# A change to a kernel

A Trainium2 kernel in raw Bass for eight cores. Each change is traced through the code before it is run; then its result is given, and at the end why.

## The inputs

From the reference program:

~~~python
kernel_name = 'mk_seq_preln_d1_jaxref_1024_35d2e1'
def setup_inputs(seed: int = 0):
    np.random.seed(seed)
    _w = jnp.asarray
    def _L0_attn_setup():
        import jax, jax.numpy as jnp
        import numpy as np
        EMBED = 1024
        N_HEAD = 16
        HEAD_DIM = EMBED // N_HEAD
        key = jax.random.key(seed)
        ks = jax.random.split(key, 9)
        def xavier(k, shape, fan_in, fan_out):
            bound = float(np.sqrt(6.0 / (fan_in + fan_out)))
            return jax.random.uniform(k, shape, jnp.float32, -bound, bound)
        x = jax.random.normal(ks[0], (4, 2048, EMBED), jnp.float32)
        wq = xavier(ks[1], (N_HEAD, EMBED, HEAD_DIM), EMBED, HEAD_DIM)
        wk = xavier(ks[2], (N_HEAD, EMBED, HEAD_DIM), EMBED, HEAD_DIM)
        wv = xavier(ks[3], (N_HEAD, EMBED, HEAD_DIM), EMBED, HEAD_DIM)
        bq = jnp.zeros((N_HEAD, 1, HEAD_DIM), jnp.float32)
        bk = jnp.zeros((N_HEAD, 1, HEAD_DIM), jnp.float32)
        bv = jnp.zeros((N_HEAD, 1, HEAD_DIM), jnp.float32)
        bnd = 1.0 / float(np.sqrt(EMBED))
        wo = jax.random.uniform(ks[4], (EMBED, EMBED), jnp.float32, -bnd, bnd)
        bo = jax.random.uniform(ks[5], (EMBED,), jnp.float32, -bnd, bnd)
        return {'x': x, 'wq': wq, 'bq': bq, 'wk': wk, 'bk': bk, 'wv': wv, 'bv': bv, 'wo': wo, 'bo': bo}
    _L0_attn_in = _L0_attn_setup()
    def _L0_ffn_setup():
        import jax, jax.numpy as jnp
        import numpy as np
        D_IN, D_HID = (1024, 4096)
        def _ternary(key, shape):
            return jax.random.randint(key, shape, -1, 2).astype(jnp.float32)
        def _tlin(x, w, s):
            return jnp.einsum('bsi,oi->bso', x, w) * s
        key = jax.random.key(seed)
        ks = jax.random.split(key, 12)
        inv = lambda fan: 1.0 / np.sqrt(fan).astype(np.float32)
        return {'x': jax.random.normal(ks[0], (4, 2048, D_IN), dtype=jnp.float32), 'w1_w': _ternary(ks[1], (D_HID, D_IN)), 'w1_s': jax.random.uniform(ks[2], (D_HID,), dtype=jnp.float32) * inv(D_IN), 'w2_w': _ternary(ks[3], (D_HID, D_IN)), 'w2_s': jax.random.uniform(ks[4], (D_HID,), dtype=jnp.float32) * inv(D_IN), 'h1_w': _ternary(ks[5], (D_HID, D_HID)), 'h1_s': jax.random.uniform(ks[6], (D_HID,), dtype=jnp.float32) * inv(D_HID), 'h2_w': _ternary(ks[7], (D_HID, D_HID)), 'h2_s': jax.random.uniform(ks[8], (D_HID,), dtype=jnp.float32) * inv(D_HID), 'w3_w': _ternary(ks[9], (D_IN, D_HID)), 'w3_s': jax.random.uniform(ks[10], (D_IN,), dtype=jnp.float32) * inv(D_HID)}
    _L0_ffn_in = _L0_ffn_setup()
    _d = {
        "L0_attn_x": _L0_attn_in["x"],
        "L0_attn_wq": _L0_attn_in["wq"],
        "L0_attn_bq": _L0_attn_in["bq"],
        "L0_attn_wk": _L0_attn_in["wk"],
        "L0_attn_bk": _L0_attn_in["bk"],
        "L0_attn_wv": _L0_attn_in["wv"],
        "L0_attn_bv": _L0_attn_in["bv"],
        "L0_attn_wo": _L0_attn_in["wo"],
        "L0_attn_bo": _L0_attn_in["bo"],
        "L0_ffn_w1_w": _L0_ffn_in["w1_w"],
        "L0_ffn_w1_s": _L0_ffn_in["w1_s"],
        "L0_ffn_w2_w": _L0_ffn_in["w2_w"],
        "L0_ffn_w2_s": _L0_ffn_in["w2_s"],
        "L0_ffn_h1_w": _L0_ffn_in["h1_w"],
        "L0_ffn_h1_s": _L0_ffn_in["h1_s"],
        "L0_ffn_h2_w": _L0_ffn_in["h2_w"],
        "L0_ffn_h2_s": _L0_ffn_in["h2_s"],
        "L0_ffn_w3_w": _L0_ffn_in["w3_w"],
        "L0_ffn_w3_s": _L0_ffn_in["w3_s"],
    }
    _x0 = _d["L0_attn_x"]
    _d["L0_attn_x"] = jax.random.normal(jax.random.fold_in(jax.random.key(seed), 1), (8, 2048, 1024), dtype=_x0.dtype)
    del _x0
    return _d
~~~

## The kernel

This version passes the check below. Parts that the changes do not touch are left out, as marked.

~~~python
import numpy as np
from contextlib import ExitStack
import concourse.bass as bass
import concourse.mybir as mybir
from concourse.bass_utils import run_bass_kernel_spmd
F32 = mybir.dt.float32
BF16 = mybir.dt.bfloat16
AF = mybir.ActivationFunctionType
ALU = mybir.AluOpType
AX = mybir.AxisListType
B, S, D, H, E, HID = 8, 2048, 1024, 16, 64, 4096
KD = D // 128
KH = HID // 128
NPAIR = H // 2
# ... lines 15 to 18 left out
AR = {
# ... lines 20 to 47 left out
    "ones2":   (177568, 4),
    "bqs":     (177600, 32),
    "bks":     (177632, 32),
    "cneg":    (177664, 32),
    "mats_lo": (0,      114688),
    "raw":     (114688, 32768),
# ... lines 54 to 62 stand in the diff
def build_nc():
    nc = bass.Bass("TRN2", target_bir_lowering=False)
    xst = nc.dram_tensor("xst", [128, KD * S], F32, kind="ExternalInput").ap()
    wq_d = nc.dram_tensor("wq", [128, 8192], F32, kind="ExternalInput").ap()
    wk_d = nc.dram_tensor("wk", [128, 8192], F32, kind="ExternalInput").ap()
    wv_d = nc.dram_tensor("wv", [128, 8192], F32, kind="ExternalInput").ap()
    wo_d = nc.dram_tensor("wo", [128, 8192], F32, kind="ExternalInput").ap()
    bq_d = nc.dram_tensor("bq", [128, 8], F32, kind="ExternalInput").ap()
    bk_d = nc.dram_tensor("bk", [128, 8], F32, kind="ExternalInput").ap()
    bv_d = nc.dram_tensor("bvr", [1, 1024], F32, kind="ExternalInput").ap()
    bo_d = nc.dram_tensor("bo", [128, 8], F32, kind="ExternalInput").ap()
    w1_d = nc.dram_tensor("w1", [KH, 128, KD * 128], F32, kind="ExternalInput").ap()
    w2_d = nc.dram_tensor("w2", [KH, 128, KD * 128], F32, kind="ExternalInput").ap()
    h1_d = nc.dram_tensor("h1", [KH, 128, KH * 128], F32, kind="ExternalInput").ap()
    h2_d = nc.dram_tensor("h2", [KH, 128, KH * 128], F32, kind="ExternalInput").ap()
    w3_d = nc.dram_tensor("w3", [KD, 128, KH * 128], F32, kind="ExternalInput").ap()
    s1_d = nc.dram_tensor("s1", [128, KH], F32, kind="ExternalInput").ap()
    s2_d = nc.dram_tensor("s2", [128, KH], F32, kind="ExternalInput").ap()
    sh1_d = nc.dram_tensor("sh1", [128, KH], F32, kind="ExternalInput").ap()
    sh2_d = nc.dram_tensor("sh2", [128, KH], F32, kind="ExternalInput").ap()
    s3_d = nc.dram_tensor("s3", [128, KD], F32, kind="ExternalInput").ap()
# ... lines 84 to 90 stand in the diff
    sp = np.zeros((16, NPAIR * 128), np.float32)
    for j in range(NPAIR):
        sp[2 * j, j * 128: j * 128 + 64] = 1.0
        sp[2 * j + 1, j * 128 + 64: j * 128 + 128] = 1.0
    selpair_c = nc.inline_tensor(sp, "selpair_c").ap()
    bo_sb = nc.alloc_sbuf_tensor("bo_sb", [128, 8], F32)[:]
# ... lines 97 to 104 left out
    def arena(name, shape, dtype, as_name=None):
        off, sz = AR[name]
        esz = 2 if dtype == BF16 else 4
        nbytes = int(np.prod(shape[1:])) * esz
        assert nbytes <= sz, (name, nbytes, sz)
        return nc.alloc_sbuf_tensor_at(as_name or name, shape, dtype,
                                       offset=arena_base + off)[:]
# ... lines 112 to 142 left out
    sqbf2 = arena("sqbf2", [128, 2 * S], BF16)
    rowbuf2 = arena("rowbuf2", [1, 2 * S], F32)
    raw = arena("raw", [128, 2 * 8192], BF16)
    wsum = arena("wsum", [128, 5 * 2048], BF16)
    c1buf = arena("c1buf", [128, 512], F32)
# ... lines 148 to 156 stand in the diff
    x2r = [nc.alloc_sbuf_tensor_at("x2r%d" % s, [128, 2048], F32,
                                   offset=arena_base + MOFF[s])[:] for s in range(9)]
    ostg = [nc.alloc_sbuf_tensor_at("ostg%d" % s, [128, 2048], F32,
                                    offset=arena_base + MOFF[s] + 8192)[:] for s in range(9)]
    n = {"v": 0, "sc": 0, "pe": 0, "exp": 0, "att": 0, "scx": 0, "dcp": 0}
    es = ExitStack()
    with es:
# ... lines 164 to 279 left out
        with nc.Block() as blk:
# ... lines 281 to 297 left out
            def _(sy):
                sy.dma_start(xbuf, xst).then_inc(s_x, 16)
                sy.dma_start(ones_sb, ones_c).then_inc(s_const, 16)
                sy.dma_start(onescol_sb, onescol_c).then_inc(s_const, 16)
# ... lines 302 to 346 left out
        ):
# ... lines 348 to 408 left out
            def emit_att(t, I, c, exp_wait=False):
# ... lines 410 to 416 left out
                elif I == 1 and c == 0:
# ... lines 418 to 431 left out
            with nc.Block() as blk:
                def emit_evac_one(v, j, w, hh):
                    v.wait_ge(s_pe, proj_pe[(j, w, hh)])
                    dst = q_sb if w == "q" else k_sb
                    bias = bqs if w == "q" else bks
                    v.wait_ge(s_v, n["v"])
                    v.tensor_scalar(
                        dst[:, j * S + hh * 1024: j * S + (hh + 1) * 1024],
# ... lines 440 to 466 left out
                def v_reduce(v, pe_val, col):
# ... lines 468 to 470 left out
                    v.reduce_max(crow[0:1, col:col + 1], ps_x[0:1, 0:1024],
                                 axis=AX.X).then_inc(s_xe, 1)
# ... lines 473 to 549 left out
                for j in range(NPAIR):
# ... lines 551 to 558 left out
                    for qq in range(4):
                        I = I0 + qq
                        @blk.tensor
                        def _(t, j=j, qq=qq, I=I, jn=jn, have_next=have_next):
# ... lines 563 to 572 left out
                            elif qq == 1 and have_next:
                                side[1] = [("qn", jn, 0)]
                                side[3] = [("qn", jn, 1)]
                            elif qq == 2 and have_next:
                                side[1] = [("kn", jn, 0)]
                                side[3] = [("kn", jn, 1)]
                            elif qq == 3 and have_next:
                                side[1] = [("cr", jn)]
                            for c in range(TC):
# ... lines 582 to 586 left out
                                for item in side.get(c, ()):
                                    kind = item[0]
                                    if kind == "v":
                                        emit_vchunk(t, item[1])
                                    elif kind == "proj":
                                        emit_proj(t, item[1], item[2], item[3])
                                    elif kind == "qn":
                                        qn_pe[(item[1], item[2])] = emit_norm(
                                            t, item[1], item[2], s2q_val[item[1]])
                                    elif kind == "kn":
# ... lines 597 to 606 left out
                        def _(v, j=j, qq=qq, I=I, jn=jn, have_next=have_next):
                            if qq == 0:
# ... lines 609 to 631 left out
                                elif have_next:
# ... lines 633 to 637 left out
                            elif qq == 1 and have_next:
                                c_qn_V(v, jn)
                            elif qq == 2 and have_next:
                                c_kn_V(v, jn)
                            elif qq == 3 and have_next:
# ... lines 643 to 677 left out
                    def _(sy, j=j, I0=I0):
                        if j == 0:
                            sy.wait_ge(s_vt, TC)
                            sy.dma_start(selpair_sb, selpair_c).then_inc(s_const, 16)
                        for qq in range(4):
                            I = I0 + qq
                            jj, qqq = ILIST[I]
                            for kk, row in ((2 * I, 2 * jj), (2 * I + 1, 2 * jj + 1)):
                                sy.wait_ge(s_v, dtmp_vals[kk])
                                if kk >= 2:
                                    sy.wait_ge(sdd[kk % 2], 16 * (kk // 2))
                                sy.dma_start(
# ... lines 690 to 724 left out
        with nc.psum_tensor("ps_sxb", [1, S], F32) as ps_sxb:
            with nc.psum_tensor("ps_wo", [128, 2 * 1024], F32) as ps_wo:
                with nc.Block() as blk:
# ... lines 728 to 731 left out
                    def _(sy):
                        for m in range(KD):
                            if m >= 2:
                                sy.wait_ge(s_v, v0 + 2 * (m - 1))
                            sy.dma_start(xrb[:, (m % 2) * S:(m % 2) * S + S],
# ... lines 737 to 787 left out
                    def _(sy):
                        for m in range(KD):
                            sy.wait_ge(s_v, v0 + 2 * m + 2)
                            sy.dma_start(x2hbm[:, m * S:(m + 1) * S],
# ... lines 792 to 843 left out
        NP = 16
        NP3 = KD // 2
        worder = [m for i in range(NP) for m in (i, i + NP)]
        stages = []
        free = [7, 8]
        cur = dict(zip(("B11", "B22", "T1", "T3", "T4", "T6", "T7"), range(7)))
        g0 = 0
# ... lines 851 to 858 stand in the diff
                g0 += NP
            stages.append(("w3", hf, dict(cur), list(free), None, g0))
            g0 += NP3
        GH = 2 * NP + NP3
        xn = [mats[7], mats[stages[3][3][0]]]
        xr_o = [stages[3][3][1], stages[7][3][1]]
        lsrc = {"h1": h1_d, "h2": h2_d, "w3": w3_d}
        lsc = {"h1": sh1_sb, "h2": sh2_sb}
        psrc = []
        for lay, hf, ins_, fr, nxt, gb in stages:
            if lay in ("h1", "h2"):
# ... lines 870 to 877 stand in the diff
        def ablk(g, name):
            o = (g % 2) * 8192 + {"A11": 0, "A12": 1, "A21": 2, "A22": 3}[name] * 2048
            return raw[:, o:o + 2048]
# ... lines 881 to 896 stand in the diff
                o = (g % 2) * 2048 + {"Y": 0, "Z": 1, "X": 2, "W": 3}[name] * 512
                return ps_f[:, o:o + 512]
            def half(c, which):
                o = (c % 2) * 2048 + which * 1024
                return ps_f[:, o:o + 1024]
            with nc.Block() as blk:
# ... lines 903 to 907 left out
                def _(g):
                    def top(p):
                        lay, r0, r1 = psrc[p]
                        if p >= 2:
                            g.wait_ge(sem["m3"], p - 1)
                            g.wait_ge(sem["S5"], p - 1)
                            g.wait_ge(sem["S1"], p - 1)
# ... lines 915 to 918 left out
                    def bot(p, after_w12=None):
                        lay, r0, r1 = psrc[p]
                        if p >= 2:
                            g.wait_ge(sem["m4"], p - 1)
                            g.wait_ge(sem["S2"], p - 1)
                            g.wait_ge(sem["S1"], p - 1)
                            g.wait_ge(sem["S6"], p - 1)
                            g.wait_ge(sem["S7"], p - 1)
                        if after_w12 is not None:
# ... lines 928 to 940 left out
                    for hf in range(2):
                        pg = hf * GH
                        if hf == 1:
                            top(pg)
                            bot(pg)
                            g.wait_ge(sem["m4"], pg)
                            g.wait_ge(sem["S2"], pg)
                            g.wait_ge(sem["S1"], pg)
# ... lines 949 to 958 left out
                        bot(pg + 1, (hf + 1) * 2 * NP)
                        for p in range(pg + 2, pg + GH):
                            top(p)
                            bot(p)
                @blk.sync
# ... lines 964 to 1019 stand in the diff
                def _(t):
                    t.wait_ge(s_v, vrows)
                    for hf in range(2):
                        ins = None
                        for nn in range(2):
# ... lines 1025 to 1032 left out
                    def product(dst, wt, mat, start, done, kwait=None):
                        ins = None
                        for k in range(NP):
                            if k == NP - 1 and kwait is not None:
                                t.wait_ge(*kwait)
                            ins = t.matmul(dst, wt[:, k * 128:(k + 1) * 128],
                                           mat[:, k * 512:(k + 1) * 512],
# ... lines 1040 to 1046 stand in the diff
                                c = hf * 2 * NP + q
                                if hf == 0 and q < 2:
                                    t.wait_ge(s_v, vnh[q])
                                if hf == 1 and q == 0:
                                    t.wait_ge(sem["xn1"], 16)
                                if hf == 1 and q < 2:
                                    for w in ("b12", "b21", "b22", "b11"):
                                        t.wait_ge(sem[w], GH - 1 + q)
                                for second in range(2):
# ... lines 1056 to 1061 left out
                                    for k in range(KD):
                                        for nn in range(2):
                                            ins = t.matmul(
                                                half(c, second)[:, nn * 512:(nn + 1) * 512],
                                                wt[:, k * 128:(k + 1) * 128],
                                                xn[hf][:, k * 1024 + nn * 512: k * 1024 + (nn + 1) * 512],
                                                start=(k == 0), stop=(k == KD - 1))
# ... lines 1069 to 1127 stand in the diff
                def _(sc):
                    sc.wait_ge(s_x2st, 16 * KD)
                    for lay, hf, mi, fr, nxt, gb in stages:
                        if lay == "w12":
                            for q in range(2 * NP):
# ... lines 1133 to 1137 left out
                                if hf == 1 and q < 2:
                                    sc.wait_ge(sem["b11"], GH)
                                    sc.wait_ge(sem["b22"], GH)
                                sc.activation(silu_t[c % 2], half(c, 0), AF.Silu,
                                              scale=s1_sb[:, m:m + 1]).then_inc(sem["silu"], 1)
                            continue
                        for i in range(NP3 if lay == "w3" else NP):
                            g = gb + i
                            sc.wait_ge(sem["m5"], g + 1)
                            if lay == "h1" and i == 0:
                                sc.wait_ge(sem["gate"], (hf + 1) * 2 * NP)
                            if g >= 1:
                                sc.wait_ge(sem["b11"], g)
                            sc.activation(c1buf, bank(g, "Y"), AF.Copy).then_inc(sem["y5"], 1)
# ... lines 1152 to 1163 stand in the diff
                            sc.activation(b21t, bank(g, "Z"), AF.Gelu,
                                          scale=ssb[:, i + NP:i + NP + 1]).then_inc(sem["b21"], 1)
                            if lay == "h1" and i == 0:
                                if hf == 0:
                                    sc.wait_ge(sem["xsp"], 16)
                                else:
                                    for w in ("o12", "o21", "o22", "o11"):
                                        sc.wait_ge(sem[w], 16 * NP3)
                            sc.wait_ge(sem["c22"], g + 1)
                            sc.activation(mats[nxt["B22"]][:, i * 512:(i + 1) * 512], c2buf, AF.Gelu,
                                          scale=ssb[:, i + NP:i + NP + 1]).then_inc(sem["b22"], 1)
                            sc.wait_ge(sem["c11"], g + 1)
                            sc.activation(mats[nxt["B11"]][:, i * 512:(i + 1) * 512], c1buf, AF.Gelu,
                                          scale=ssb[:, i:i + 1]).then_inc(sem["b11"], 1)
                @blk.vector
                def _(v):
                    for hf in range(2):
# ... lines 1181 to 1183 left out
                        for k in range(KD):
                            xk = mats[7 + hf][:, k * 1024:(k + 1) * 1024]
# ... lines 1186 to 1192 left out
                    def sums_52(g):
                        wait_top(g)
                        if g >= 1:
                            v.wait_ge(sem["m5"], g)
                        v.tensor_add(ssum("S5"), ablk(g, "A11"), ablk(g, "A12")).then_inc(sem["S5"], 1)
                        wait_bot(g)
                        if g >= 1:
                            v.wait_ge(sem["m2"], g)
                        v.tensor_add(ssum("S2"), ablk(g, "A21"), ablk(g, "A22")).then_inc(sem["S2"], 1)
                    def sum_1(g):
                        if g >= 1:
                            v.wait_ge(sem["m1"], g)
                        v.tensor_add(ssum("S1"), ablk(g, "A11"), ablk(g, "A22")).then_inc(sem["S1"], 1)
                    def sums_67(g):
                        if g >= 1:
                            v.wait_ge(sem["m6"], g)
                        v.tensor_sub(ssum("S6"), ablk(g, "A21"), ablk(g, "A11")).then_inc(sem["S6"], 1)
# ... lines 1210 to 1216 stand in the diff
                                c = hf * 2 * NP + q
# ... lines 1218 to 1233 stand in the diff
                                v.scalar_tensor_tensor(
                                    d1, half(c, 1)[:, 512:1024], s2_sb[:, m:m + 1],
                                    silu_t[c % 2][:, 512:1024], ALU.mult, ALU.mult
                                ).then_inc(sem["gate"], 1)
                                if lo:
                                    continue
                                v.wait_ge(sem["gate"], c + 1)
                                b11 = mats[mi["B11"]][:, ks]
                                b22 = mats[mi["B22"]][:, ks]
                                v.tensor_sub(mats[mi["T3"]][:, ks], b12t, b22).then_inc(sem["t12"], 1)
                                v.tensor_sub(mats[mi["T4"]][:, ks], b21t, b11).then_inc(sem["t12"], 1)
                                v.tensor_add(mats[mi["T1"]][:, ks], b11, b22).then_inc(sem["t12"], 1)
                                v.tensor_add(mats[mi["T6"]][:, ks], b11, b12t).then_inc(sem["t12"], 1)
                                v.tensor_add(mats[mi["T7"]][:, ks], b21t, b22).then_inc(sem["t12"], 1)
                                if i == NP - 4:
                                    sums_52(hf * GH)
                                    sum_1(hf * GH)
                                    sums_67(hf * GH)
                            continue
                        np_ = NP3 if lay == "w3" else NP
                        if lay == "w3":
                            xo = fr[1]
                        for i in range(np_):
                            g = gb + i
                            more = g + 1 < 2 * GH and g + 1 != GH
# ... lines 1259 to 1269 stand in the diff
                                v.scalar_tensor_tensor(
# ... lines 1271 to 1289 stand in the diff
                            v.wait_ge(sem["ca"], g + 1)
                            v.wait_ge(sem["b12"], g + 1)
# ... lines 1292 to 1302 stand in the diff
                            v.wait_ge(sem["b21"], g + 1)
# ... lines 1304 to 1337 stand in the diff
    x = np.asarray(ins["L0_attn_x"], np.float32)
    def stage_w(wmat):
        WT = np.ascontiguousarray(np.asarray(wmat, np.float32).T)
        kin, kout = WT.shape
        KC, MT = kin // 128, kout // 128
# ... lines 1343 to 1353 left out
    woT = np.ascontiguousarray(np.asarray(ins["L0_attn_wo"], np.float32).T)
# ... lines 1355 to 1363 left out
    bo_st = np.ascontiguousarray(np.asarray(ins["L0_attn_bo"], np.float32).reshape(KD, 128).T)
# ... lines 1365 to 1369 left out
    s1_st = np.ascontiguousarray(np.asarray(ins["L0_ffn_w1_s"], np.float32).reshape(KH, 128).T)
    s2_st = np.ascontiguousarray(np.asarray(ins["L0_ffn_w2_s"], np.float32).reshape(KH, 128).T)
    sh1_st = np.ascontiguousarray(np.asarray(ins["L0_ffn_h1_s"], np.float32).reshape(KH, 128).T)
    sh2_st = np.ascontiguousarray(np.asarray(ins["L0_ffn_h2_s"], np.float32).reshape(KH, 128).T)
    s3_st = np.ascontiguousarray(np.asarray(ins["L0_ffn_w3_s"], np.float32).reshape(KD, 128).T)
    nc = build_nc()
    in_maps = []
    for c in range(B):
        xc = np.ascontiguousarray(
            x[c].T.reshape(KD, 128, S).transpose(1, 0, 2).reshape(128, KD * S))
        in_maps.append({
            "xst": xc, "wq": wq_st, "wk": wk_st, "wv": wv_st, "wo": wo_st,
            "bq": bq_st, "bk": bk_st, "bvr": bv_st, "bo": bo_st,
            "w1": w1_st, "w2": w2_st, "h1": h1_st, "h2": h2_st, "w3": w3_st,
# ... lines 1384 to 1387 left out
    for c in range(B):
        o = np.asarray(res.results[c]["out_fm"], np.float32)
        outs.append(o.reshape(128, KD, S).transpose(1, 0, 2).reshape(D, S).T)
    return np.ascontiguousarray(np.stack(outs, 0))
~~~

## The check

Each version is built for the chip and then run in the instruction-level simulator with its race detector on. The run must end, and the outputs must be finite and agree with the reference within bounds. A version can fail by a data race, a semaphore race, a deadlock, NaN or inf, wrong values, a read of memory that it has not written, or a refusal by the build. The simulator fills memory that was never written with NaN and refuses most reads of bytes that still belong to an earlier tile.

## Change 1, to the kernel above

~~~diff
--- before.py
+++ after.py
@@ -54,9 +54,7 @@
     "wsum":    (147456, 20480),
     "c1buf":   (167936, 2048),
     "c2buf":   (169984, 2048),
-    "b12t":    (172032, 1024),
-    "b21t":    (173056, 1024),
-    "tstage":  (174080, 5120),
+    "btile":   (172032, 4096),
     "act_bf":  (179200, 32768),
 }
 ARENA_SIZE = 211968
@@ -84,7 +82,7 @@
     out_fm = nc.dram_tensor("out_fm", [128, KD * S], F32, kind="ExternalOutput").ap()
     x2hbm = nc.dram_tensor("x2hbm", [128, KD * S], F32, kind="Internal").ap()
     xn1d = nc.dram_tensor("xn1d", [128, KD * THALF], BF16, kind="Internal").ap()
-    tsp = [nc.dram_tensor("tsp%d" % b, [5, 128, 15 * 512], BF16, kind="Internal").ap()
+    bsp = [nc.dram_tensor("bsp%d" % b, [2, 128, 15 * 512], BF16, kind="Internal").ap()
            for b in range(4)]
     ones_c = nc.inline_tensor(np.ones((1, 128), np.float32), "ones_c").ap()
     onescol_c = nc.inline_tensor(np.ones((128, 1), np.float32), "onescol_c").ap()
@@ -148,9 +146,7 @@
     c2buf = arena("c2buf", [128, 512], F32)
     silu_t = [arena("c1buf", [128, 1024], BF16, "silu0"),
               arena("c2buf", [128, 1024], BF16, "silu1")]
-    b12t = arena("b12t", [128, 512], BF16)
-    b21t = arena("b21t", [128, 512], BF16)
-    tstage = arena("tstage", [128, 5 * 512], BF16)
+    btile = arena("btile", [128, 2 * 1024], BF16)
     MOFF = [s * 16384 for s in range(7)] + [AR["act_bf"][0], AR["act_bf"][0] + 16384]
     mats = [nc.alloc_sbuf_tensor_at("mat%d" % s, [128, 8192], BF16,
                                     offset=arena_base + MOFF[s])[:] for s in range(9)]
@@ -851,8 +847,8 @@
         for hf in range(2):
             stages.append(("w12", hf, dict(cur), list(free), None, None))
             for lay in ("h1", "h2"):
-                nxt = {"B11": free[0], "B22": free[1], "T3": cur["B22"], "T4": cur["B11"],
-                       "T1": cur["T3"], "T6": cur["T4"], "T7": cur["T1"]}
+                nxt = {"B11": free[0], "B22": free[1], "T1": cur["T1"], "T3": cur["T3"],
+                       "T4": cur["T4"], "T6": cur["B22"], "T7": cur["B11"]}
                 stages.append((lay, hf, dict(cur), list(free), nxt, g0))
                 free = [cur["T6"], cur["T7"]]
                 cur = nxt
@@ -870,8 +866,6 @@
                 psrc += [(lay, i, i + NP) for i in range(NP)]
             elif lay == "w3":
                 psrc += [(lay, i, i + NP3) for i in range(NP3)]
-        TN = {"T3": 0, "T7": 1, "T1": 2, "T4": 3, "T6": 4}
-        LOADS = ("T3", "T4", "T1", "T6", "T7")
         SN = {"S5": 0, "S2": 1, "S1": 2, "S6": 3, "S7": 4}
         def ssum(name):
             return wsum[:, SN[name] * 2048:(SN[name] + 1) * 2048]
@@ -881,16 +875,19 @@
         def wslot(idx):
             o = 8192 + 4096 + (idx % 4) * 1024
             return raw[:, o:o + 1024]
-        def tidx(lay, hf, i):
-            return hf * 2 * NP + (NP if lay == "h2" else 0) + i
+        def pt(p):
+            o = (p % 2) * 1024
+            return btile[:, o:o + 512], btile[:, o + 512:o + 1024]
+        def bound(lay, hf):
+            return None if lay is None else hf * 2 + (1 if lay == "h2" else 0)
         sem = {}
         for nm in ("w1", "w2", "m5", "m2", "m3", "m4", "m1", "m6", "m7",
                    "silu", "y5", "b12", "b21", "b22", "b11",
                    "gate", "t12", "T", "s", "x1s", "ca", "c22", "cb", "c11",
                    "S5", "S2", "S1", "S6", "S7",
                    "top0", "top1", "bot0", "bot1", "wl0", "wl1", "wl2", "wl3",
-                   "sp", "tlT3", "tlT4", "tlT1", "tlT6", "tlT7",
-                   "xsp", "xn1", "xr", "o12", "o21", "o22", "o11"):
+                   "sp0", "sp1", "ldB12", "ldB21", "bkT1", "bkT3", "bkT4", "bkT6", "bkT7",
+                   "xsp", "xn1", "xr12", "xr21", "xr22", "xr11", "o12", "o21", "o22", "o11"):
             sem[nm] = es.enter_context(nc.semaphore("f_" + nm))
         with nc.psum_tensor("ps_f", [128, 4096], F32) as ps_f:
             def bank(g, name):
@@ -964,56 +961,48 @@
                 def _(sy):
                     sy.wait_ge(s_v, vnh[1])
                     sy.dma_start(xn1d, mats[8]).then_inc(sem["xsp"], 16)
-                    lb = -1
-                    nsp = 0
                     for lay, hf, mi, fr, nxt, gb in stages:
                         if lay in ("h1", "h2"):
-                            lb += 1
+                            lb = bound(lay, hf)
                             for i in range(NP - 1):
-                                sy.wait_ge(sem["T"], 5 * (tidx(lay, hf, i) + 1))
+                                sy.wait_ge(sem["b12"], gb + i + 1)
+                                sy.wait_ge(sem["b21"], gb + i + 1)
+                                o = ((gb + i) % 2) * 1024
                                 sy.dma_start(
-                                    tsp[lb].rearrange("t p c -> p t c")[:, :, i * 512:(i + 1) * 512],
-                                    tstage.rearrange("p (t c) -> p t c", t=5)
-                                ).then_inc(sem["sp"], 16)
-                                nsp += 1
-                            gl = gb + NP
-                            freed = {"T3": "m5", "T4": "m2", "T1": "m3", "T6": "m4", "T7": "m1"}
-                            for t in LOADS:
-                                sy.wait_ge(sem["sp"], 16 * nsp)
-                                sy.wait_ge(sem[freed[t]], gl)
-                                sy.dma_start(mats[nxt[t]][:, 0:8 * 512],
-                                             tsp[lb][TN[t]][:, 0:8 * 512]
-                                             ).then_inc(sem["tl" + t], 16)
-                                sy.dma_start(mats[nxt[t]][:, 8 * 512:15 * 512],
-                                             tsp[lb][TN[t]][:, 8 * 512:15 * 512]
-                                             ).then_inc(sem["tl" + t], 16)
+                                    bsp[lb].rearrange("t p c -> p t c")[:, :, i * 512:(i + 1) * 512],
+                                    btile[:, o:o + 1024].rearrange("p (t c) -> p t c", t=2)
+                                ).then_inc(sem["sp%d" % (i % 2)], 16)
+                            sy.wait_ge(sem["sp0"], 16 * 8 * (lb + 1))
+                            sy.wait_ge(sem["sp1"], 16 * 7 * (lb + 1))
+                            sy.wait_ge(sem["m5"], gb + NP)
+                            sy.dma_start(mats[nxt["T6"]][:, 0:15 * 512], bsp[lb][0]
+                                         ).then_inc(sem["ldB12"], 16)
+                            sy.wait_ge(sem["m2"], gb + NP)
+                            sy.dma_start(mats[nxt["T7"]][:, 0:15 * 512], bsp[lb][1]
+                                         ).then_inc(sem["ldB21"], 16)
                         elif lay == "w3":
                             xo = fr[1]
+                            pieces = (("12", 0, 1), ("21", 1, 0), ("22", 1, 1), ("11", 0, 0))
+                            def load_x2(i, w, r, nn):
+                                o = (i + r * NP3) * S + hf * 1024 + nn * 512
+                                p = (2 * r + nn) * 512
+                                sy.dma_start(x2r[xo][:, p:p + 512], x2hbm[:, o:o + 512]
+                                             ).then_inc(sem["xr" + w], 16)
+                            sy.wait_ge(sem["m7"], gb)
+                            for w, r, nn in pieces:
+                                load_x2(0, w, r, nn)
+                            if hf == 0:
+                                sy.wait_ge(sem["xsp"], 16)
+                                sy.dma_start(xn[1], xn1d).then_inc(sem["xn1"], 16)
                             for i in range(NP3):
-                                gg = gb + i
-                                if i == 0:
-                                    sy.wait_ge(sem["m7"], gg)
-                                else:
-                                    for w in ("b12", "b21", "b22", "b11"):
-                                        sy.wait_ge(sem[w], gg)
-                                for r in range(2):
-                                    m = i + r * NP3
-                                    sy.dma_start(
-                                        x2r[xo][:, r * 1024:(r + 1) * 1024],
-                                        x2hbm[:, m * S + hf * 1024: m * S + hf * 1024 + 1024]
-                                    ).then_inc(sem["xr"], 16)
-                                if i == 0 and hf == 0:
-                                    sy.wait_ge(sem["xsp"], 16)
-                                    sy.dma_start(xn[1], xn1d).then_inc(sem["xn1"], 16)
-                                for w, r, nn in (("b12", 0, 1), ("b21", 1, 0),
-                                                 ("b22", 1, 1), ("b11", 0, 0)):
-                                    m = i + r * NP3
-                                    sy.wait_ge(sem[w], gg + 1)
-                                    o = m * S + hf * 1024 + nn * 512
-                                    sy.dma_start(
-                                        out_fm[:, o:o + 512],
-                                        ostg[xo][:, (2 * r + nn) * 512:(2 * r + nn + 1) * 512]
-                                    ).then_inc(sem["o" + w[1:]], 16)
+                                for w, r, nn in pieces:
+                                    sy.wait_ge(sem["b" + w], gb + i + 1)
+                                    o = (i + r * NP3) * S + hf * 1024 + nn * 512
+                                    p = (2 * r + nn) * 512
+                                    sy.dma_start(out_fm[:, o:o + 512], ostg[xo][:, p:p + 512]
+                                                 ).then_inc(sem["o" + w], 16)
+                                    if i + 1 < NP3:
+                                        load_x2(i + 1, w, r, nn)
                     for w in ("o12", "o21", "o22", "o11"):
                         sy.wait_ge(sem[w], 16 * 2 * NP3)
                 @blk.tensor
@@ -1040,7 +1029,6 @@
                                            start=(start and k == 0), stop=(k == NP - 1),
                                            skip_group_check=not start)
                         ins.then_inc(sem[done], 1)
-                    ntl = 0
                     for lay, hf, mi, fr, nxt, gb in stages:
                         if lay == "w12":
                             for q in range(2 * NP):
@@ -1069,59 +1057,54 @@
                                     ins.then_inc(sem["w2" if second else "w1"], 1)
                             continue
                         np_ = NP3 if lay == "w3" else NP
-                        loaded = lay != "h1"
-                        if loaded:
-                            ntl += 1
+                        lb = bound({"h2": "h1", "w3": "h2"}.get(lay), hf)
                         for i in range(np_):
                             g = gb + i
-                            first = i == 0
-                            tfirst = tidx("h2" if lay == "h2" else "h1", hf, 0)
-                            if lay == "w3":
-                                tfirst = tidx("h2", hf, NP)
+                            first = i == 0 and lay != "h1"
                             if lay == "h1" and i < 2:
                                 t.wait_ge(sem["silu"], (hf + 1) * 2 * NP - 1 + i)
                                 t.wait_ge(sem["gate"], (hf + 1) * 2 * NP - 1 + i)
-                            if first and not loaded:
+                            if lay == "h1" and i == 0:
                                 t.wait_ge(sem["t12"], 5 * NP * (hf + 1))
                             if g >= 2:
                                 t.wait_ge(sem["b12"], g - 1)
                                 t.wait_ge(sem["c22"], g - 1)
                             t.wait_ge(sem["S5"], g + 1)
-                            if first and loaded:
+                            if first:
                                 t.wait_ge(sem["b22"], g - 1)
                             product(bank(g, "Y"), ssum("S5"), mats[mi["B22"]], True, "m5",
-                                    (sem["b22"], g) if first and loaded else None)
+                                    (sem["b22"], g) if first else None)
                             if g >= 2:
                                 t.wait_ge(sem["b21"], g - 1)
                                 t.wait_ge(sem["c11"], g - 1)
                             t.wait_ge(sem["S2"], g + 1)
-                            if first and loaded:
+                            if first:
                                 t.wait_ge(sem["b11"], g - 1)
                             product(bank(g, "Z"), ssum("S2"), mats[mi["B11"]], True, "m2",
-                                    (sem["b11"], g) if first and loaded else None)
+                                    (sem["b11"], g) if first else None)
+                            t.wait_ge(sem["S1"], g + 1)
+                            if first:
+                                t.wait_ge(sem["bkT1"], lb + 1)
+                            product(bank(g, "X"), ssum("S1"), mats[mi["T1"]], True, "m1",
+                                    (sem["T"], 5 * (lb + 1)) if first else None)
                             t.wait_ge(sem["top%d" % (g % 2)], 16 * (g // 2 + 1))
                             t.wait_ge(sem["y5"], g + 1)
-                            if first and loaded:
-                                t.wait_ge(sem["tlT3"], 32 * ntl)
-                                t.wait_ge(sem["T"], 5 * tfirst)
+                            if first:
+                                t.wait_ge(sem["bkT3"], lb + 1)
                             product(bank(g, "Y"), ablk(g, "A11"), mats[mi["T3"]], False, "m3")
                             t.wait_ge(sem["bot%d" % (g % 2)], 16 * (g // 2 + 1))
                             t.wait_ge(sem["s"], g + 1)
-                            if first and loaded:
-                                t.wait_ge(sem["tlT4"], 32 * ntl)
+                            if first:
+                                t.wait_ge(sem["bkT4"], lb + 1)
                             product(bank(g, "Z"), ablk(g, "A22"), mats[mi["T4"]], False, "m4")
-                            t.wait_ge(sem["S1"], g + 1)
-                            if first and loaded:
-                                t.wait_ge(sem["tlT1"], 32 * ntl)
-                            product(bank(g, "X"), ssum("S1"), mats[mi["T1"]], True, "m1")
                             t.wait_ge(sem["S6"], g + 1)
-                            if first and loaded:
-                                t.wait_ge(sem["tlT6"], 32 * ntl)
+                            if first:
+                                t.wait_ge(sem["bkT6"], lb + 1)
                             product(bank(g, "W"), ssum("S6"), mats[mi["T6"]], True, "m6")
                             t.wait_ge(sem["S7"], g + 1)
                             t.wait_ge(sem["x1s"], g + 1)
-                            if first and loaded:
-                                t.wait_ge(sem["tlT7"], 32 * ntl)
+                            if first:
+                                t.wait_ge(sem["bkT7"], lb + 1)
                             product(bank(g, "X"), ssum("S7"), mats[mi["T7"]], False, "m7")
                 n["pe"] += 2
                 @blk.scalar
@@ -1152,12 +1135,18 @@
                             if lay == "w3":
                                 continue
                             ssb = lsc[lay]
-                            tg = tidx(lay, hf, i)
+                            b12t, b21t = pt(g)
+                            lb = bound(lay, hf)
                             sc.wait_ge(sem["m3"], g + 1)
-                            if i == 0 and lay == "h1":
+                            if i < 2 and lay == "h1":
                                 sc.wait_ge(sem["t12"], 5 * NP * (hf + 1))
-                            if tg >= 1:
-                                sc.wait_ge(sem["T"], 5 * tg)
+                            elif i == 0:
+                                sc.wait_ge(sem["sp0"], 16 * 8 * lb)
+                            elif i == 1:
+                                sc.wait_ge(sem["T"], 5 * lb)
+                            else:
+                                sc.wait_ge(sem["sp%d" % (i % 2)],
+                                           16 * ((8 - i % 2) * lb + i // 2))
                             sc.activation(b12t, bank(g, "Y"), AF.Gelu,
                                           scale=ssb[:, i:i + 1]).then_inc(sem["b12"], 1)
                             sc.wait_ge(sem["m4"], g + 1)
@@ -1210,7 +1199,6 @@
                         if g >= 1:
                             v.wait_ge(sem["m7"], g)
                         v.tensor_sub(ssum("S7"), ablk(g, "A12"), ablk(g, "A22")).then_inc(sem["S7"], 1)
-                    nxr = 0
                     for lay, hf, mi, fr, nxt, gb in stages:
                         if lay == "w12":
                             for q in range(2 * NP):
@@ -1218,16 +1206,19 @@
                                 m = worder[q]
                                 i = q // 2
                                 lo = m < NP
+                                b12t, b21t = pt(i)
                                 v.wait_ge(sem["w2"], c + 1)
                                 v.wait_ge(sem["silu"], c + 1)
                                 ks = slice(i * 512, (i + 1) * 512)
                                 d0 = mats[mi["B11"]][:, ks] if lo else b21t
                                 d1 = b12t if lo else mats[mi["B22"]][:, ks]
-                                if q >= 2:
-                                    v.wait_ge(sem["t12"], 5 * (hf * NP + i))
+                                if q >= 4:
+                                    v.wait_ge(sem["t12"], 5 * (hf * NP + i - 1))
                                 if hf == 1 and q == 0:
                                     v.wait_ge(sem["m7"], GH)
-                                    v.wait_ge(sem["T"], 5 * 2 * NP)
+                                    v.wait_ge(sem["T"], 5 * 2)
+                                    v.wait_ge(sem["sp0"], 16 * 8 * 2)
+                                    v.wait_ge(sem["sp1"], 16 * 7 * 2)
                                 v.scalar_tensor_tensor(
                                     d0, half(c, 1)[:, 0:512], s2_sb[:, m:m + 1],
                                     silu_t[c % 2][:, 0:512], ALU.mult, ALU.mult)
@@ -1259,11 +1250,27 @@
                             v.wait_ge(sem["m2"], g + 1)
                             v.wait_ge(sem["y5"], g + 1)
                             v.tensor_add(c1buf, bank(g, "Z"), c1buf).then_inc(sem["s"], 1)
+                            if i == 0 and lay != "h1":
+                                kb = slice(0, 15 * 512)
+                                lbp = bound({"h2": "h1", "w3": "h2"}[lay], hf)
+                                v.wait_ge(sem["bkT3"], lbp + 1)
+                                v.tensor_add(mats[mi["T6"]][:, kb], mats[mi["T6"]][:, kb],
+                                             mats[mi["B11"]][:, kb]).then_inc(sem["bkT6"], 1)
+                                v.wait_ge(sem["bkT4"], lbp + 1)
+                                v.tensor_add(mats[mi["T7"]][:, kb], mats[mi["T7"]][:, kb],
+                                             mats[mi["B22"]][:, kb]).then_inc(sem["bkT7"], 1)
                             if more:
                                 sums_52(g + 1)
+                            v.wait_ge(sem["m1"], g + 1)
+                            v.wait_ge(sem["s"], g + 1)
+                            if g >= 1:
+                                v.wait_ge(sem["b22"], g)
+                            v.tensor_sub(c2buf, bank(g, "X"), c1buf).then_inc(sem["x1s"], 1)
+                            if more:
+                                sum_1(g + 1)
                             if lay == "w3":
-                                v.wait_ge(sem["xr"], 32 * (hf * NP3 + i + 1))
                                 no = hf * NP3 + i
+                                v.wait_ge(sem["xr12"], 16 * (no + 1))
                                 v.wait_ge(sem["m3"], g + 1)
                                 if no >= 1:
                                     v.wait_ge(sem["o12"], 16 * no)
@@ -1271,19 +1278,24 @@
                                     ostg[xo][:, 512:1024], bank(g, "Y"), s3_sb[:, i:i + 1],
                                     x2r[xo][:, 512:1024], ALU.mult, ALU.add).then_inc(sem["b12"], 1)
                                 v.wait_ge(sem["m4"], g + 1)
+                                v.wait_ge(sem["xr21"], 16 * (no + 1))
                                 if no >= 1:
                                     v.wait_ge(sem["o21"], 16 * no)
                                 v.scalar_tensor_tensor(
                                     ostg[xo][:, 1024:1536], bank(g, "Z"),
                                     s3_sb[:, i + NP3:i + NP3 + 1],
                                     x2r[xo][:, 1024:1536], ALU.mult, ALU.add).then_inc(sem["b21"], 1)
-                            v.wait_ge(sem["m1"], g + 1)
-                            v.wait_ge(sem["s"], g + 1)
-                            if g >= 1:
-                                v.wait_ge(sem["b22"], g)
-                            v.tensor_sub(c2buf, bank(g, "X"), c1buf).then_inc(sem["x1s"], 1)
-                            if more:
-                                sum_1(g + 1)
+                            else:
+                                lb = bound(lay, hf)
+                                kb = slice(0, 15 * 512)
+                                if i == NP - 1:
+                                    v.wait_ge(sem["b11"], g)
+                                    v.tensor_add(mats[nxt["T1"]][:, kb], mats[nxt["B11"]][:, kb],
+                                                 mats[nxt["B22"]][:, kb]).then_inc(sem["bkT1"], 1)
+                                    v.wait_ge(sem["ldB12"], 16 * (lb + 1))
+                                    v.wait_ge(sem["m3"], g + 1)
+                                    v.tensor_sub(mats[nxt["T3"]][:, kb], mats[nxt["T6"]][:, kb],
+                                                 mats[nxt["B22"]][:, kb]).then_inc(sem["bkT3"], 1)
                             v.wait_ge(sem["m6"], g + 1)
                             v.wait_ge(sem["x1s"], g + 1)
                             v.tensor_add(c2buf, bank(g, "W"), c2buf).then_inc(sem["ca"], 1)
@@ -1292,11 +1304,17 @@
                             v.tensor_add(c2buf, bank(g, "Y"), c2buf).then_inc(sem["c22"], 1)
                             if lay == "w3":
                                 v.wait_ge(sem["c22"], g + 1)
+                                v.wait_ge(sem["xr22"], 16 * (no + 1))
                                 if no >= 1:
                                     v.wait_ge(sem["o22"], 16 * no)
                                 v.scalar_tensor_tensor(
                                     ostg[xo][:, 1536:2048], c2buf, s3_sb[:, i + NP3:i + NP3 + 1],
                                     x2r[xo][:, 1536:2048], ALU.mult, ALU.add).then_inc(sem["b22"], 1)
+                            if lay != "w3" and i == NP - 1:
+                                v.wait_ge(sem["ldB21"], 16 * (lb + 1))
+                                v.wait_ge(sem["m4"], g + 1)
+                                v.tensor_sub(mats[nxt["T4"]][:, kb], mats[nxt["T7"]][:, kb],
+                                             mats[nxt["B11"]][:, kb]).then_inc(sem["bkT4"], 1)
                             v.wait_ge(sem["m7"], g + 1)
                             v.tensor_sub(c1buf, bank(g, "X"), c1buf).then_inc(sem["cb"], 1)
                             v.wait_ge(sem["cb"], g + 1)
@@ -1304,34 +1322,26 @@
                             v.tensor_add(c1buf, bank(g, "Z"), c1buf).then_inc(sem["c11"], 1)
                             if lay == "w3":
                                 v.wait_ge(sem["c11"], g + 1)
+                                v.wait_ge(sem["xr11"], 16 * (no + 1))
                                 if no >= 1:
                                     v.wait_ge(sem["o11"], 16 * no)
                                 v.scalar_tensor_tensor(
                                     ostg[xo][:, 0:512], c1buf, s3_sb[:, i:i + 1],
                                     x2r[xo][:, 0:512], ALU.mult, ALU.add).then_inc(sem["b11"], 1)
-                                if more:
-                                    sums_67(g + 1)
-                                continue
-                            tg = tidx(lay, hf, i)
-                            ks = slice(i * 512, (i + 1) * 512)
-                            b11 = mats[nxt["B11"]][:, ks]
-                            b22 = mats[nxt["B22"]][:, ks]
-                            if i < NP - 1:
-                                dst = {t: tstage[:, TN[t] * 512:(TN[t] + 1) * 512] for t in TN}
-                            else:
-                                dst = {t: mats[nxt[t]][:, ks] for t in TN}
-                            nsp = (tg // NP) * (NP - 1) + i
-                            if i < NP - 1 and nsp >= 1:
-                                v.wait_ge(sem["sp"], 16 * nsp)
-                            v.wait_ge(sem["b22"], g + 1)
-                            v.tensor_sub(dst["T3"], b12t, b22).then_inc(sem["T"], 1)
-                            v.tensor_add(dst["T7"], b21t, b22).then_inc(sem["T"], 1)
                             if more:
                                 sums_67(g + 1)
-                            v.wait_ge(sem["b11"], g + 1)
-                            v.tensor_add(dst["T1"], b11, b22).then_inc(sem["T"], 1)
-                            v.tensor_sub(dst["T4"], b21t, b11).then_inc(sem["T"], 1)
-                            v.tensor_add(dst["T6"], b11, b12t).then_inc(sem["T"], 1)
+                            if lay != "w3" and i == NP - 1:
+                                ks = slice(i * 512, (i + 1) * 512)
+                                b12t, b21t = pt(g)
+                                b11 = mats[nxt["B11"]][:, ks]
+                                b22 = mats[nxt["B22"]][:, ks]
+                                v.wait_ge(sem["b22"], g + 1)
+                                v.wait_ge(sem["b11"], g + 1)
+                                v.tensor_add(mats[nxt["T1"]][:, ks], b11, b22).then_inc(sem["T"], 1)
+                                v.tensor_sub(mats[nxt["T3"]][:, ks], b12t, b22).then_inc(sem["T"], 1)
+                                v.tensor_sub(mats[nxt["T4"]][:, ks], b21t, b11).then_inc(sem["T"], 1)
+                                v.tensor_add(mats[nxt["T6"]][:, ks], b11, b12t).then_inc(sem["T"], 1)
+                                v.tensor_add(mats[nxt["T7"]][:, ks], b21t, b22).then_inc(sem["T"], 1)
     return nc
 def kernel(**inputs):
     ins = inputs
~~~

### Trace

1. Hunks in order.
- Arena: `b12t`, `b21t` and `tstage` become `btile` (172032, 4096).
- DRAM: `tsp` becomes `bsp`, four tensors of [2,128,7680].
- Slot rotation: T1, T3 and T4 stay put; T6 takes the old B22 slot and T7 the old B11 slot.
- Helpers: `pt(p)` picks a half of `btile`; `bound` numbers the stage ends 0..3. Semaphores `sp0/1`, `ldB*`, `bk*` and `xr12..11` are new.
- Sync: stores B12/B21 tiles, reloads them into T6/T7, and moves x2 in four pieces.
- Tensor: m1 moves ahead of m3, with new first-trip waits.
- Scalar: new waits before `b12t` is written.
- Vector: w12 uses `pt(i)`; bulk T sums are added; x1s and S1 move earlier; per-tile T remains only for i = 15.

2. Space and names. `btile` ends at 176128, inside the old `tstage` range (to 179200). [128,2048] BF16 is 4096 bytes, so the assert holds. No printed line still uses `tidx`, `TN`, `LOADS`, `ntl` or `tsp`. The semaphore list grows by six, to 56 here; the Trainium skill gives 256 per core. The arena's other entries are left out. Slot 1 is now first written at w12 q = 3 (`b21t`) and at q = 2 (`b12t`), both after `w2`, so after the PE's norm matmuls.

3. Rotation by hand. At the start B11,B22,T1,T3,T4,T6,T7 = 0..6, free = 7,8.
- h1: next B11=7, B22=8, T6=1, T7=0; free = 5,6.
- h2: next B11=5, B22=6, T6=8, T7=7; free = 1,0.
- w3: `xo`=0, xn[1]=mats[1].
- hf 1, h1: next B11=1, B22=0, T6=6, T7=5; free = 8,7. h2: next B11=8, B22=7, T6=0, T7=1; free = 6,5; w3 `xo`=5.

No next slot collides with a live one, except the deliberate T6/T7 takeovers. gb = 0, 16, 32, 40, 56, 72: all even, so `pt(g)` parity equals i's parity.

4. Can a `btile` half be overwritten while its store still reads it? Even i of 0..14 gives 8 stores on sp0, odd i gives 7 on sp1. Scalar at i=2 waits sp0 ≥ 16(8lb+1), so store 0 is done. i=3 waits sp1 ≥ 16(7lb+1). i=15 waits sp1 ≥ 16(7lb+7), the store of i=13. At h2 i=0 it waits sp0 ≥ 128·lb, covering i=14. At h2 i=1 it waits T ≥ 5·lb, and vector's T block was the last reader of half 1. h1 i<2 waits all t12. Each reuse is covered.

5. Could sp0 be met by mixed increments? Store i+2 waits b12 ≥ gb+i+3, and that activation waited for store i's sp0. So one DMA at a time is in flight per semaphore, which is what the DMA page of the Trainium skill asks for.

6. w12 reuse: `if q >= 4: ... 5 * (hf * NP + i - 1)`. At i=2 the wait is for tile 0's five sums, the last users of half 0. At hf 1, q=0 waits m7 ≥ 40, T ≥ 10, sp0 ≥ 256 and sp1 ≥ 224: exactly two stages of 8 and 7 stores. Ordered.

7. Reloads. T6's slot held B22, last read by m5; sync waits m5 ≥ gb+16 and all stores. T7's slot held B11; sync waits m2 ≥ gb+16. Both fill columns 0..7679, and vector writes 7680..8191 separately. That last block: m2 ≥ g+1 was waited, and `sums_52(g+1)` waits m5 ≥ g+1. DMA shapes are [128,2,512] both sides, then [128,7680] both sides.

8. Bulk T1, T3, T4 at i=15. T1 follows waits m1 ≥ g+1, b22 ≥ g and b11 ≥ g, so tiles 0..14 of next B11/B22 are complete and the old T1 is consumed. T3 waits ldB12 and m3 ≥ g+1; T4 waits ldB21 and m4 ≥ g+1. Signs: B12−B22 and B21−B11, as in w12. The i=15 blocks read `pt(g)` after b12, b21, b22 and b11 ≥ g+1, the first two waited before c22 and c11.

9. T6 and T7 in place at the next stage's i=0. T6 still holds raw B12, read by bulk T3; `v.wait_ge(sem["bkT3"], lbp + 1)` orders that read before the write, and bkT4 does so for T7. Vector had waited for both loads in the previous stage. B11+B12 and B21+B22 agree with w12. The PE waits bkT6 before m6 and bkT7 before m7; column 15 is covered by T ≥ 5(lb+1) within m1, which precedes every other T product on the PE queue, in program order.

10. Deadlock at a boundary, g=15 to 16? Vector at 15 waits ldB12: sync needs stores up to i=14 (all b12/b21 ≥ 15) and m5 ≥ 16. m3 needs y5 from scalar only. m4 needs `s`, already issued. m6/m7 need S6/S7 of 15, made at the end of 14, and x1s, issued before the bulk sums. c22 needs b12, which waits only sp1. Then T fires, and PE g=16 m1 gets S1(17), T and bkT1. Vector at 16 needs m2 and y5 before bkT6, and neither waits on bkT6. No cycle appears.

11. Moved m1 and PSUM. Does X at g overwrite an unread X of g−2? Its last reader is cb(g−2), before c11; PE waits c11 ≥ g−1 before m2, ahead of m1. After w12, gate ≥ 31 frees banks 0..3 and gate ≥ 32 the rest. m7 waits x1s, so no accumulation meets vector's read. m1 starts its own bank X, so it clears no bits of Y or Z between m5 and m3.

12. Moved x1s and S1. c2buf's write waits b22 ≥ g; at g=0 silu1's reader ended at `gate` c+1. S1(g+1) follows m1 ≥ g+1. Its A11/A22 inputs were waited for in `sums_52(g+1)`. Tops and bots for p wait only on sums of p−2 or earlier in the printed lines, so earlier S1 adds no cycle; lines 915 to 918 are not shown.

13. w3 pieces. "12" is r=0, nn=1: offset 512; 21 is 1024; 22 is 1536; 11 is 0. These match the four vector reads. The next load of a piece follows b{w} ≥ gb+i+1, after vector has read it; vector waits 16·(no+1), with one load in flight. ostg reuse waits o{w}. The first load waits m7 ≥ gb, so h2's T7 slot is drained; xn[1] goes to h2's T6 slot, drained too. Vector's order 12, 21, 22, 11 equals sync's order.

14. Weighing. No fault was found in the printed lines. The riskiest new access is the in-place T6 sum on a slot that was B22, then a DMA target, then T3's source; m5 ≥ gb+NP, ldB12 and bkT3 close it, and bkT6 holds m6. Residual doubt lies in the hidden arena entries. The forecast is a pass.

Verdict before the run: it passes the check (chance of passing: 85 in 100).

### Result

The version passed the check. It also gave the right result on a Trainium2 chip.

## Why change 1 passed

A near version failed with a semaphore race:

~~~text
SemaphoreRace: Activation (I-20421) waits for semaphore $157 f_sp >= 16, which can be met by SP (I-8557) (incremented it to 16) and also by SP (I-8560) (incremented it to 32): on hardware the wait may pass after either.
~~~

From that version to this one (the hunks that bear on the fault; one other is left out):

~~~diff
--- before.py
+++ after.py
@@ -887,5 +887,5 @@
                    "S5", "S2", "S1", "S6", "S7",
                    "top0", "top1", "bot0", "bot1", "wl0", "wl1", "wl2", "wl3",
-                   "sp", "ldB12", "ldB21", "bkT1", "bkT3", "bkT4", "bkT6", "bkT7",
+                   "sp0", "sp1", "ldB12", "ldB21", "bkT1", "bkT3", "bkT4", "bkT6", "bkT7",
                    "xsp", "xn1", "xr12", "xr21", "xr22", "xr11", "o12", "o21", "o22", "o11"):
             sem[nm] = es.enter_context(nc.semaphore("f_" + nm))
@@ -973,7 +972,7 @@
                                     bsp[lb].rearrange("t p c -> p t c")[:, :, i * 512:(i + 1) * 512],
                                     btile[:, o:o + 1024].rearrange("p (t c) -> p t c", t=2)
-                                ).then_inc(sem["sp"], 16)
-                                nsp += 1
-                            sy.wait_ge(sem["sp"], 16 * nsp)
+                                ).then_inc(sem["sp%d" % (i % 2)], 16)
+                            sy.wait_ge(sem["sp0"], 16 * 8 * (lb + 1))
+                            sy.wait_ge(sem["sp1"], 16 * 7 * (lb + 1))
                             sy.wait_ge(sem["m5"], gb + NP)
                             sy.dma_start(mats[nxt["T6"]][:, 0:15 * 512], bsp[lb][0]
@@ -1142,9 +1141,11 @@
                             if i < 2 and lay == "h1":
                                 sc.wait_ge(sem["t12"], 5 * NP * (hf + 1))
-                            elif i < 2:
-                                sc.wait_ge(sem["sp"], 16 * (NP - 1) * lb)
+                            elif i == 0:
+                                sc.wait_ge(sem["sp0"], 16 * 8 * lb)
+                            elif i == 1:
                                 sc.wait_ge(sem["T"], 5 * lb)
                             else:
-                                sc.wait_ge(sem["sp"], 16 * ((NP - 1) * lb + i - 1))
+                                sc.wait_ge(sem["sp%d" % (i % 2)],
+                                           16 * ((8 - i % 2) * lb + i // 2))
                             sc.activation(b12t, bank(g, "Y"), AF.Gelu,
                                           scale=ssb[:, i:i + 1]).then_inc(sem["b12"], 1)
@@ -1217,5 +1218,6 @@
                                     v.wait_ge(sem["m7"], GH)
                                     v.wait_ge(sem["T"], 5 * 2)
-                                    v.wait_ge(sem["sp"], 16 * 2 * (NP - 1))
+                                    v.wait_ge(sem["sp0"], 16 * 8 * 2)
+                                    v.wait_ge(sem["sp1"], 16 * 7 * 2)
                                 v.scalar_tensor_tensor(
                                     d0, half(c, 1)[:, 0:512], s2_sb[:, m:m + 1],
~~~

The easiest place to break is the two-half `btile`: the store of tile i may still be reading its half when ScalarE writes tile i+2. The near version counted every store on one semaphore and waited `16 * ((NP - 1) * lb + i - 1)`. At lb 0, i = 2 that is 16, the value in the message. The stores of tiles 0 and 1, the first two to raise `sp` (to 16 and to 32 in the message), use different halves, and nothing orders their completions. So 16 did not prove that the store of tile 0 had finished.

The deciding rule is in the message and on the Trainium skill's DMA page: two in-flight DMAs that share a semaphore, with nothing to order their increments, make an intermediate count ambiguous.

Here `.then_inc(sem["sp%d" % (i % 2)], 16)` gives each half its own count. Store i+2 is issued only after `b12` reaches gb+i+3. The activation that raises it has already waited for store i on the same semaphore, so one store per semaphore is in flight. At w12 of hf 1 the waits are 256 on `sp0` and 224 on `sp1`, the full totals of two stages. In the kernel before change 1, `v.wait_ge(sem["sp"], 16 * nsp)` came before each tile after the first was written to `tstage`, so its single `sp` had one store in flight.

The trace in hindsight. The forecast was right. Step 5 decided it, with step 4: stores alternate by half, and each activation from i = 2 on waits for the earlier store of its half.

Four steps are false in detail. Steps 3 and 6 take `GH` as 40. `NP3 = KD // 2` is 4, so `GH` is 36, the `gb` values are 0, 16, 32, 36, 52 and 68, and the w12 wait is m7 ≥ 36; all `gb` are still even, so the parity argument stands. Step 3 also leaves out that T1, T3 and T4 are rewritten in their own live slots, which step 8 orders. Step 10 says "c22 needs b12, which waits only sp1"; ScalarE first waits `sc.wait_ge(sem["m3"], g + 1)`. Step 12 says top and bot "wait only on sums of p−2 or earlier"; they also wait for `m3` and `m4` to count p − 1, the products of p − 2. Neither opens a cycle. The `m3` of g = 15 waits on no reload, and the `m3` and `m4` of p − 2 wait at most, through `bkT3` and `bkT4`, on the reload at the end of the stage before, which needs only that stage's stores, `m5` and `m2`.

The pass settles the doubt about hidden arena entries for this version. Step 12 also left lines 915 to 918 unseen.

To carry over. When a staging buffer becomes double-buffered, check that its DMA completion semaphore is split by slot too, or that every increment a wait does not count is ordered after that wait or after the increments it counts; a running count over two unordered stores does not show which one finished until it reaches their total.
